# A change to a kernel

A Trainium2 kernel in raw Bass. Each change is traced through the code before it is run; then its result is given, and at the end why.

## The inputs

From the reference program:

~~~python
kernel_name = 'mk_adaln_ffn_d1_seqx_r4_ede8f9'
_drawn_inputs = setup_inputs
def setup_inputs(seed: int=0):
    np.random.seed(seed)
    _w = jnp.asarray
    def _rec_inputs():
        import jax
        import jax.numpy as jnp
        _rk = jax.random.key(seed)
        x = -0.000125 + 0.9999 * jax.random.normal(jax.random.fold_in(_rk, 1), (32, 256, 256), jnp.float32)
        _lenS = 256 - jax.random.randint(jax.random.fold_in(_rk, 7), (32,), 0, max(1, 256 // 4) + 1, jnp.int32)
        _lenS2 = 256 - jax.random.randint(jax.random.fold_in(_rk, 8), (32,), 0, max(1, 256 // 4) + 1, jnp.int32)
        cond_1024 = 0.00513981 + 1.0024 * jax.random.normal(jax.random.fold_in(_rk, 11), (32, 256), jnp.float32)
        return (x, cond_1024)
    x, cond_1024 = _rec_inputs()
    def _L0_cond_setup():
        import jax, jax.numpy as jnp
        import numpy as np
        IN_FEATURES = 256
        OUT_FEATURES = 256
        BATCH = 32
        SEQ = 256
        EPS = 1e-08
        key = jax.random.key(seed)
        k1, k2, k3 = jax.random.split(key, 3)
        Efou = jax.random.normal(k1, (BATCH, SEQ, IN_FEATURES), dtype=jnp.float32)
        y = jax.random.normal(k2, (BATCH, IN_FEATURES), dtype=jnp.float32)
        weight = jax.random.normal(k3, (IN_FEATURES, OUT_FEATURES), dtype=jnp.float32)
        return {'Efou': Efou, 'y': y, 'weight': weight}
    _L0_cond_all = _L0_cond_setup()
    _L0_cond_in = {k: v for k, v in _L0_cond_all.items() if k in ('weight',)}
    del _L0_cond_all
    def _L0_ffn_setup():
        import jax, jax.numpy as jnp
        import numpy as np
        B, S, D = (4, 512, 256)
        EXP = 4
        H = EXP * D
        E = 8
        TOP_K = 2
        key = jax.random.key(seed)
        ks = jax.random.split(key, 8)
        scale1 = 1.0 / np.sqrt(D)
        scale2 = 1.0 / np.sqrt(H)
        x = jax.random.normal(ks[0], (B, S, D), dtype=jnp.float32)
        W1 = jax.random.uniform(ks[1], (E, D, H), jnp.float32, -scale1, scale1)
        b1 = jax.random.uniform(ks[2], (E, H), jnp.float32, -scale1, scale1)
        W2 = jax.random.uniform(ks[3], (E, H, D), jnp.float32, -scale2, scale2)
        b2 = jax.random.uniform(ks[4], (E, D), jnp.float32, -scale2, scale2)
        Wr = jax.random.uniform(ks[5], (D, E), jnp.float32, -scale1, scale1)
        br = jax.random.uniform(ks[6], (E,), jnp.float32, -scale1, scale1)
        return {'input_emb': x, 'W1': W1, 'b1': b1, 'W2': W2, 'b2': b2, 'Wr': Wr, 'br': br}
    _L0_ffn_all = _L0_ffn_setup()
    _L0_ffn_in = {k: v for k, v in _L0_ffn_all.items() if k in ('W1', 'b1', 'W2', 'b2', 'Wr', 'br')}
    del _L0_ffn_all
    return {'x': x, 'cond_1024': cond_1024, 'L0_cond_weight': _L0_cond_in['weight'], 'L0_ffn_W1': _L0_ffn_in['W1'], 'L0_ffn_b1': _L0_ffn_in['b1'], 'L0_ffn_W2': _L0_ffn_in['W2'], 'L0_ffn_b2': _L0_ffn_in['b2'], 'L0_ffn_Wr': _L0_ffn_in['Wr'], 'L0_ffn_br': _L0_ffn_in['br']}
def setup_inputs(seed=0):
    import zlib
    import numpy as np
    out = dict(_drawn_inputs(seed))
    spreads = {}
    factors = {'L0_ffn_b1': 5.447, 'L0_ffn_b2': 4.419}
    for name, (base, spread) in spreads.items():
        noise = np.random.default_rng([zlib.crc32(name.encode()), seed]).standard_normal(out[name].shape)
        drawn = base * np.exp(spread * noise) if base else spread * noise
        out[name] = jnp.asarray(drawn.astype(out[name].dtype))
    for name, factor in factors.items():
        out[name] = (out[name] * factor).astype(out[name].dtype)
    return out
~~~

## The kernel

This version passes the check below. Parts that the changes do not touch are left out, as marked.

~~~python
import concourse.bass as bass
from concourse import mybir
from contextlib import ExitStack
def bass_adaln_moe_ffn(
    nc: bass.Bass,
    x: bass.AP,
    xT: bass.AP,
    condT: bass.AP,
    w: bass.AP,
    wT: bass.AP,
    wr: bass.AP,
    br: bass.AP,
    experts: bass.AP,
    b1: bass.AP,
    b2: bass.AP,
    slot_weight: bass.AP,
    out: bass.AP,
):
    f32 = mybir.dt.float32
    f32r = mybir.dt.float32r
    bf16 = mybir.dt.bfloat16
    i32 = mybir.dt.int32
    ALU = mybir.AluOpType
    ACT = mybir.ActivationFunctionType
    AX = mybir.AxisListType
    ds = bass.ds
    P = 128
    T, D = x.shape
    DC = D // P
    B = condT.shape[2]
    S = T // B
    ST = S // P
    NT = T // P
    E = br.shape[0]
    HC = b1.shape[2]
    NQ = experts.shape[1]
    CQ = HC // NQ
    QW = experts.shape[3]
    W1Q = DC * CQ * P
    TOPK = 2
    Q = (out.shape[0] - T) // P
    TB = Q * P
    MAXB = (TOPK * T + E * (TB - 1)) // TB
    NSC = MAXB * Q
    NJ = -(-T // TB)
    ZW = D + E
    EPS = 1e-8
    LAG = 2
    NHP = 3
    NHX = 4
    HP = 2
    U = 8
    XG = 2
    NS = 4
    NX = 4
    NZ = 3
    GT = U * ST
    NG = NT // GT
    HT = NT // 2
    N_PICK = 17
    FAR = -3.0e38
    NOWHERE = 1024.0
    JW = 2 * E * 2
    TG = P // JW
    NTG = NT // TG
    HG = NTG // 2
    BG = 512 // P
    NSEG = 2 * E
    NJ1 = T // 2 // TB
    N1 = -(-(TOPK * T // 2 - E * (TB - 1)) // TB)
    NSC1 = N1 * Q
    NB_MIN = -(-TOPK * T // TB)
    HOT = 4
    AHOT = 3
    EARLY_ACT = (4,)
    EARLY_POOL = (1, 3, 5)
    LATE_ACT = (8, 9, 12)
    EARLY_DVE = tuple(g for g in range(HG) if g not in EARLY_ACT + EARLY_POOL)
    LATE_DVE = tuple(g for g in range(HG, NTG) if g not in LATE_ACT)
    INIT = 8
    EARLY_COPIES = 3
    z_rows = nc.dram_tensor("z_rows", (T + TB, ZW), f32, kind="Internal").ap()
    d_rows = nc.dram_tensor("d_rows", (B, ZW), f32, kind="Internal").ap()
    ctx = ExitStack()
    with ctx:
        def sb(name, shape, dt, stack=ctx):
            return stack.enter_context(nc.sbuf_tensor(name, shape, dt))
        def sem(name):
            return ctx.enter_context(nc.semaphore(name))
        idx_all = sb("idx_all", [P, NSC + Q], i32)
        idx_early = sb("idx_early", [P, NSC1], i32)
# ... lines 92 to 98 left out
        b1_all = sb("b1_all", [P, E, HC], f32)
        b2_all = sb("b2_all", [P, E, D], f32)
        ident = sb("ident", [P, P], f32)
        ident_r = sb("ident_r", [P, P], f32r)
# ... lines 103 to 109 left out
        raw = [sb(f"raw{k}", [P, QW], f32) for k in range(NQ)]
        w_hi = [sb(f"w_hi{k}", [P, QW], f32r) for k in range(NQ // 2)]
        w_lo = [sb(f"w_lo{k}", [P, QW], f32r) for k in range(NQ // 2)]
        z_row = sb("z_row", [P, Q, ZW], f32)
        r_next = sb("r_next", [P, Q], f32)
        r_cur = sb("r_cur", [P, Q], f32)
        cond_sb = sb("cond_sb", [P, DC, B], f32)
# ... lines 117 to 137 left out
        before = sb("before", [P, P], bf16)
# ... lines 139 to 163 left out
        steps = sb("steps", [P, NJ], f32)
        blocks = sb("blocks", [P, MAXB + 1], f32)
        ended = sb("ended", [P, MAXB + 1], f32)
        row_no = sb("row_no", [P, 1], f32)
        iota_row = sb("iota_row", [P, P], bf16)
        iota_col = sb("iota_col", [P, NSC], f32)
        weight_j = sb("weight_j", [P, NTG], f32)
# ... lines 171 to 175 left out
        work = ExitStack()
        tie_late = sb("tie_late", [P, HT, E], f32, work)
        rest_late = sb("rest_late", [P, HT, E], f32, work)
        rank_late = sb("rank_late", [P, HT, E], f32, work)
        over_late = sb("over_late", [P, 2, TOPK, HT], f32, work)
        col_hot = sb("col_hot", [P, NTG, NSC], bf16, work)
        past_late = sb("past_late", [P, MAXB + 1, NSEG], f32, work)
        work.close()
        z_once = sb("z_once", [P, GT, ZW], f32)
        z_of_group = (z_all[:, GT:2 * GT, :], z_once[:], z_all[:, 0:GT, :], z_all[:, GT:2 * GT, :])
# ... lines 186 to 195 left out
        stage_b = ExitStack()
# ... lines 197 to 199 left out
        h_hi = [sb(f"h_hi{i}", [P, TB], f32r, stage_b) for i in range(NHX)]
        h_lo = [sb(f"h_lo{i}", [P, TB], f32r, stage_b) for i in range(NHX)]
        z_hi = sb("z_hi", [P, DC, TB], f32r, stage_b)
        z_lo = sb("z_lo", [P, DC, TB], f32r, stage_b)
        y = sb("y", [P, Q, D], f32, stage_b)
        b2_r = sb("b2_r", [P, Q, D], f32, stage_b)
        hot = sb("hot", [P, TOPK, HT, 2, E, 2], bf16, stage_b)
        column = [sb(f"column{o}", [P, E, NT], f32, stage_b) for o in range(2)]
        at_first = sb("at_first", [P, E, NT], f32, stage_b)
        col_of = sb("col_of", [P, NT, 2, E, 2], bf16, stage_b)
        row_hot = [sb(f"row_hot{g}", [P, TG, TOPK, P], bf16, stage_b) for g in range(HOT)]
# ... lines 211 to 216 left out
        psum = ctx.enter_context(nc.psum_tensor("psum", [P, 8, 512], f32))
# ... lines 218 to 231 left out
        h_ps = [bank[i] for i in range(HP)]
        y_ps = [bank[NHP + q] for q in range(Q)]
# ... lines 234 to 262 left out
        s_init = sem("s_init")
# ... lines 264 to 281 left out
        s_part = sem("s_part")
# ... lines 283 to 292 left out
        s_idxg = sem("s_idxg")
        s_idxp = sem("s_idxp")
        s_get = sem("s_get")
        s_put = sem("s_put")
        s_zt = sem("s_zt")
        s_zhi = sem("s_zhi")
        s_zlo = sem("s_zlo")
        s_rnext = sem("s_rnext")
# ... lines 301 to 304 left out
        s_hhi = sem("s_hhi")
        s_hlo = sem("s_hlo")
        s_h2 = sem("s_h2")
        s_y = sem("s_y")
        N_CONST = 20
        N_INPUTS = 4
        N_BIAS = 2
        N_EARLY = 2
        N_BLOCKS = 5
        def back(c):
            return NHP if c >= NHP else c + 1 + (HC - 1 - c) % NHP
        def by_tile(a):
            return a.rearrange("p e n -> p n e")
        def blocks_of(eng):
            eng.wait_ge(s_blocks, N_BLOCKS)
            return eng.value_load(n_blocks[0:1, 0:1], min_val=NB_MIN, max_val=MAXB)
        def last_of(eng):
            return eng.value_load(n_blocks[0:1, 1:2], min_val=NB_MIN - 1, max_val=MAXB - 1)
        def row_hot_at(g):
            if g in LATE_DVE:
                n = LATE_DVE.index(g)
                return row_hot[n][:] if n < HOT else row_hot3[n - HOT][:]
            if g in EARLY_DVE:
                return row_hot[EARLY_DVE.index(g)][:]
            if g in EARLY_POOL:
                return row_hot3[EARLY_POOL.index(g)][:]
            return row_hot2[(EARLY_ACT + LATE_ACT).index(g) % AHOT][:]
        def is_early(b):
            return isinstance(b, int) and b < N1
        def expert_of(eng, b):
            if is_early(b):
                eng.wait_ge(s_early, N_EARLY)
                return eng.value_load(early_expert[0:1, b:b + 1], min_val=0, max_val=E - 1)
            if isinstance(b, int):
                eng.wait_ge(s_blocks, N_BLOCKS)
            return eng.value_load(block_expert[0:1, ds(b, 1)], min_val=0, max_val=E - 1)
        def segment_of(eng, b):
            if is_early(b):
                return eng.value_load(early_expert[0:1, b:b + 1], min_val=0, max_val=E - 1)
            return eng.value_load(block_segment[0:1, ds(b, 1)], min_val=0, max_val=NSEG - 1)
        block = ctx.enter_context(nc.Block())
        @block.sync
        def _(sp):
            sp.dma_start(cond_sb[:], condT).then_inc(s_in, 16)
            sp.dma_start(w_sb[:], w.rearrange("(c p) o -> p c o", p=P)).then_inc(s_in, 16)
            sp.dma_start(wT_sb[:], wT.rearrange("(c p) i -> p c i", p=P)).then_inc(s_in, 16)
            sp.dma_start(wr_sb[:], wr.rearrange("(c p) e -> p c e", p=P)).then_inc(s_in, 16)
            for g in range(U // XG):
                sp.dma_start(x_buf[:, g], xT[:, :, g * XG * S:(g + 1) * XG * S]).then_inc(s_x[g], 16)
            def copy_x(i):
                rows = T // INIT
                sp.dma_start(out[ds(i * rows, rows), :], x[ds(i * rows, rows), :]).then_inc(s_init, 16)
            def store_z(g):
                sp.wait_ge(s_pick, (g + 1) * N_PICK)
                sp.dma_start(z_rows[ds(g * GT * P, GT * P), :].rearrange("(n p) z -> p n z", p=P),
                             z_of_group[g]).then_inc(s_zst[g], 16)
            def load_weights(e, k):
                sp.dma_start(raw[k][:], experts[e, k]).then_inc(s_raw[k], 16)
            def load_x(i, g):
                sp.wait_ge(s_xs, ((i - 1) * U + (g + 1) * XG) * DC)
                sp.dma_start(x_buf[:, g], xT[:, :, ds((i * U + g * XG) * S, XG * S)]).then_inc(s_x[g], 16)
# ... lines 366 to 371 left out
            def load_d(i):
                if i >= 2:
                    sp.wait_ge(s_z, (i - 1) * U)
                sp.dma_start(d_rep[:, i % 2].rearrange("p b z -> p (b z)"),
                             d_rows[i * U:(i + 1) * U, :].rearrange("(a b) z -> a (b z)", a=1)
                             .to_broadcast([P, U * ZW])).then_inc(s_drep[i], 16)
# ... lines 378 to 393 left out
            for k in range(NQ):
                load_weights(0, k)
            sp.dma_start(b1_all[:], b1).then_inc(s_expert_bias, 16)
            sp.dma_start(b2_all[:].rearrange("p e d -> p (e d)"),
                         b2.rearrange("(a e) d -> a (e d)", a=1).to_broadcast([P, E * D])).then_inc(s_expert_bias, 16)
            for q in range(Q):
                sp.dma_start(z_rows[T + q * P:T + (q + 1) * P, :], zero[:]).then_inc(s_spare, 16)
            for i in range(1, EARLY_COPIES):
                copy_x(i)
            sp.wait_ge(s_get, 16 * Q)
            for i in range(EARLY_COPIES, INIT):
                copy_x(i)
            sp.wait_ge(s_early, N_EARLY)
            for g in range(1, NSEG):
                if g == E + 1:
                    sp.wait_ge(s_blocks, N_BLOCKS)
                b = sp.value_load(blocks_to[0:1, g - 1:g], min_val=0, max_val=MAXB)
                for k in range(NQ):
                    sp.wait_ge(s_raw[k], g * 16)
                    sp.wait_ge(s_wlo, b * NQ + k + 1)
                    load_weights(g % E, k)
            sp.wait_ge(s_init, INIT * 16)
        @block.gpsimd
        def _(pool):
# ... lines 418 to 447 left out
            def x_lo_of(b):
                pool.wait_ge(s_xhi, b + 1)
                pool.tensor_tensor(out=x_lo[b % NX][:], in0=x_s[b % NS][:], in1=x_hi[b % NX][:].bitcast(f32),
                                   op=ALU.subtract).then_inc(s_xlo, 1)
            def router_columns(b):
                if b >= 2:
                    pool.wait_ge(s_zps, b - 1)
                pool.tensor_copy(w_m[b % 2][:, :, :, D:ZW], m_all[:, :, :, b * E:(b + 1) * E]).then_inc(s_wm, 1)
            for b in range(B):
                x_lo_of(b)
# ... lines 458 to 468 left out
            def fetch(b, index, rows):
                for q in range(Q):
                    pool.indirect_dma_start(
                        out=z_row[:, q, :], out_offset=None, in_=rows,
                        in_offset=bass.IndirectOffsetOnAxis(ap=index[:, b * Q + q:b * Q + q + 1], axis=0)
                    ).then_inc(s_get, 16)
            def rows_written():
                for g in range(2, NG):
                    pool.wait_ge(s_zst[g], 16)
            def gather(b):
                pool.tensor_copy(idx_get[:], idx_all[:, ds(b * Q, Q)]).then_inc(s_idxg, 1)
                pool.wait_ge(s_spare, Q * 16)
                pool.wait_ge(s_idxg, b - 1)
                for q in range(Q):
                    pool.indirect_dma_start(
                        out=z_row[:, q, :], out_offset=None, in_=z_rows,
                        in_offset=bass.IndirectOffsetOnAxis(ap=idx_get[:, q:q + 1], axis=0)).then_inc(s_get, 16)
            def row_free(b):
                pool.wait_ge(s_zt, b + 1)
                pool.wait_ge(s_rnext, b + 1)
            def y_ready(b):
                pool.wait_ge(s_y, (b + 1) * Q)
                pool.wait_ge(s_put, (b + 1) * (16 * Q))
            def put_early(b):
                for q in range(Q):
                    pool.indirect_dma_start(
                        out=out, out_offset=bass.IndirectOffsetOnAxis(ap=idx_early[:, b * Q + q:b * Q + q + 1], axis=0),
                        in_=y[:, q, :], in_offset=None, compute_op=ALU.add).then_inc(s_put, 16)
            def scatter_add(b):
                pool.tensor_copy(idx_put[:], idx_all[:, ds(b * Q, Q)]).then_inc(s_idxp, 1)
                pool.wait_ge(s_init, INIT * 16)
                pool.wait_ge(s_idxp, b + 1)
                for q in range(Q):
                    pool.indirect_dma_start(
                        out=out, out_offset=bass.IndirectOffsetOnAxis(ap=idx_put[:, q:q + 1], axis=0),
                        in_=y[:, q, :], in_offset=None, compute_op=ALU.add).then_inc(s_put, 16)
            pool.memset(idx_get[:], 0).then_inc(s_idxg, N1 - 1)
            pool.memset(idx_put[:], 0).then_inc(s_idxp, N1 - 1)
            pool.wait_ge(s_idxg, N1 - 1)
            pool.wait_ge(s_idxp, N1 - 1)
            pool.wait_ge(s_zst[0], 16)
            pool.wait_ge(s_zst[1], 16)
            pool.wait_ge(s_idx_early, 1)
            fetch(0, idx_early, z_rows[0:T // 2, :])
            for b in range(N1):
                row_free(b)
                if b + 1 < N1:
                    fetch(b + 1, idx_early, z_rows[0:T // 2, :])
                else:
                    pool.wait_ge(s_idx, 2)
                    rows_written()
                    pool.wait_ge(s_spare, Q * 16)
                    fetch(b + 1, idx_all, z_rows)
                if b == 1:
                    pool.wait_ge(s_init, INIT * 16)
                if b >= 1:
                    y_ready(b - 1)
# ... lines 526 to 539 left out
        def _(act):
# ... lines 541 to 543 left out
            def x_s_of(b):
                if b % XG == 0:
                    act.wait_ge(s_x[b % U // XG], (b // U + 1) * 16)
                for c in range(DC):
                    act.activation(x_s[b % NS][:, c, :],
                                   x_buf[:, b % U // XG, c, (b % XG) * S:(b % XG + 1) * S],
                                   ACT.Copy, scale=ys[:, c, b:b + 1]).then_inc(s_xs, 1)
            def x_hi_of(b):
                act.wait_ge(s_xs, (b + 1) * DC)
                act.activation(x_hi[b % NX][:], x_s[b % NS][:], ACT.Copy).then_inc(s_xhi, 1)
# ... lines 554 to 568 left out
            def aways(n, r, g, half):
                if half == 0 and n >= 1:
                    act.wait_ge(s_rowhot2, n)
                for t in range(half * TG // 2, (half + 1) * TG // 2):
                    for k in range(TOPK):
                        act.activation(away[:, t, k, :], iota_row[:], ACT.Abs,
                                       bias=neg_row[:, k, (g - r * HG) * TG + t:(g - r * HG) * TG + t + 1]
                                       ).then_inc(s_away, 1)
            def row_hot_of(n):
                if n >= AHOT:
                    act.wait_ge(s_part, (EARLY_ACT + LATE_ACT)[n - AHOT] + 1)
                act.wait_ge(s_away, (n + 1) * TG * TOPK)
                act.activation(row_hot2[n % AHOT][:], away[:], ACT.Relu, bias=ones[:, 0:1],
                               scale=-1.0).then_inc(s_rowhot2, 1)
            def hot_scaled(r, k):
                act.wait_ge(s_hot, 2 * (r + 1))
                act.activation(hot[:, k, :, 1], hot[:, k, :, 0], ACT.Copy, scale=row_no[:, 0:1]).then_inc(s_hot2, 1)
            def partial_of(g):
                act.wait_ge(s_part, (g // BG + 1) * BG)
                act.activation(partial[:, g * P:(g + 1) * P], part_ps[g // BG][:, (g % BG) * P:(g % BG + 1) * P],
                               ACT.Copy, scale=weight_j[:, g:g + 1]).then_inc(s_psb, 1)
            def col_of_of(r, o, a):
                act.wait_ge(s_column, 2 * r + o + 1)
                tiles = slice(0, NT if r else HT)
                act.activation(col_of[:, tiles, a, :, o], by_tile(column[o][:, :, tiles]), ACT.Copy,
                               bias=float(o)).then_inc(s_colof, 1)
            act.wait_ge(s_bias, N_BIAS * 16)
            act.wait_ge(s_negrow, 1)
# ... lines 597 to 599 left out
                hot_scaled(0, k)
            aways(0, 0, EARLY_ACT[0], 1)
            row_hot_of(0)
            for g in range(BG):
                partial_of(g)
            for o in range(2):
                for a in range(2):
                    col_of_of(0, o, a)
            for g in range(BG, HG):
                partial_of(g)
            def weights_hi(b, k, seg, fresh):
                act.wait_ge(s_raw[k], seg * 16 + 16)
                if not fresh:
                    act.wait_ge(s_h2, (b - 1) * HC + (k + 1) * CQ)
                act.activation(w_hi[k][:], raw[k][:], ACT.Copy).then_inc(s_whi, 1)
            def z_hi_of(b, fresh):
                act.wait_ge(s_zt, b + 1)
                if not fresh:
                    act.wait_ge(s_h1, b * HC)
                for c in range(DC):
                    act.activation(z_hi[:, c, :], zt_ps[c][:, 0:TB], ACT.Copy).then_inc(s_zhi, 1)
            def second_half(b, c):
                if (b, c) == (0, 7):
# ... lines 623 to 628 left out
                                      z_of_group[g]).then_inc(s_zst[g], 16)
                if (b, c) == (5, 6):
                    act.wait_ge(s_negrow, 2)
                    aways(1, 1, LATE_ACT[0], 0)
                if (b, c) == (5, 7):
                    aways(1, 1, LATE_ACT[0], 1)
                if b == 6 and c in (0, 2):
                    hot_scaled(1, c // 2)
                if (b, c) == (6, 3):
                    row_hot_of(1)
                if (b, c) == (6, 6):
                    aways(2, 1, LATE_ACT[1], 0)
                if (b, c) == (6, 7):
                    aways(2, 1, LATE_ACT[1], 1)
                if (b, c) == (7, 3):
                    row_hot_of(2)
                if (b, c) == (7, 6):
                    aways(3, 1, LATE_ACT[2], 0)
                if (b, c) == (7, 7):
                    aways(3, 1, LATE_ACT[2], 1)
                if (b, c) == (8, 3):
                    row_hot_of(3)
                if b in (8, 9) and c in (0, 2):
                    g = HG + (b - 8) * BG + c
                    partial_of(g)
# ... lines 654 to 659 left out
            def block_of_act(b, fresh):
# ... lines 661 to 664 left out
                for c in range(HC):
                    act.wait_ge(s_h1, b * HC + c + 1)
                    if not (fresh and c < NHP):
                        act.wait_ge(s_hlo, b * HC + c + 1 - back(c))
                    act.activation(h[c % NHP][:], h_ps[c % HP][:, 0:TB], ACT.Relu,
                                   bias=b1_all[:, ds(e, 1), c]).then_inc(s_relu, 1)
                    if c == 0:
                        weights_hi(b, 2, seg, fresh)
                    if c == 1:
                        act.wait_ge(s_rcur, b + 1)
                        for q in range(Q):
                            act.activation(b2_r[:, q, :], b2_all[:, ds(e, 1), :].rearrange("p a d -> p (a d)"),
                                           ACT.Copy, scale=r_cur[:, q:q + 1]).then_inc(s_b2r, 1)
                    if c == 2:
                        weights_hi(b, 3, seg, fresh)
# ... lines 680 to 698 left out
        def _(dve):
            done = {}
            def step(ins, s):
                done[s.name] = done.get(s.name, 0) + 1
                ins.then_inc(s, 1)
                dve.wait_ge(s, done[s.name])
# ... lines 705 to 739 left out
            def z_of(b):
                dve.wait_ge(s_zps, b + 1)
                g, u = b // U, b % U
                if u == 0:
                    dve.wait_ge(s_drep[g], 16)
                if b == (NG - 1) * U:
                    dve.wait_ge(s_zst[0], 16)
                dve.tensor_tensor(out=z_of_group[g][:, u * ST:(u + 1) * ST, :], in0=z_ps[b % NZ],
                                  in1=d_rep[:, g % 2, u:u + 1, :].to_broadcast([P, ST, ZW]), op=ALU.mult).then_inc(s_z, 1)
# ... lines 749 to 762 left out
                def over_e(a):
                    return a[:, 0:width].unsqueeze(2).to_broadcast([P, width, E])
# ... lines 765 to 812 left out
            PICK = ((1, 2), (3, 4), (5, 6), (7, 8), (9, 10), (11, 12), (13, 14), (15, 16, 17))
            def last(s):
                dve.wait_ge(s, done[s.name])
            def signal(ins, s):
                done[s.name] = done.get(s.name, 0) + 1
                ins.then_inc(s, 1)
            def by_expert(a, n):
                return a.unsqueeze(2).to_broadcast([P, E, n])
            def position(n, r):
# ... lines 822 to 861 left out
                if n in (10, 11):
                    if r:
                        dve.wait_ge(s_part, HG)
                    o = 11 - n
                    dve.tensor_tensor(out=hot[:, :, :, 0, :, o], in0=picks[:, :, half, :],
# ... lines 867 to 871 left out
            def row_hot_of(r, g):
                if r:
                    dve.wait_ge(s_part, HG)
                t = (g - r * HG) * TG
                dve.tensor_tensor(out=row_hot_at(g).rearrange("p t k r -> p k t r"),
                                  in0=iota_row[:].unsqueeze(1).unsqueeze(1).to_broadcast([P, TOPK, TG, P]),
                                  in1=(row[:] if r else row_ps)[:, :, t:t + TG].unsqueeze(3).to_broadcast([P, TOPK, TG, P]),
                                  op=ALU.is_equal).then_inc(s_rowhot, 1)
            def full_blocks():
                c1 = incl[0][:, :, HT - 1]
                signal(dve.tensor_tensor(out=more[:, :, 0:NJ1], in0=by_expert(c1, NJ1),
                                         in1=steps[:, 1:NJ1 + 1].unsqueeze(1).to_broadcast([P, E, NJ1]), op=ALU.is_ge), s_block)
                last(s_block)
                signal(dve.tensor_reduce(full_e[:], more[:, :, 0:NJ1], AX.X, ALU.add), s_block)
                last(s_block)
                signal(dve.tensor_tensor_scan(ends[:, 0:E], ones[:, 0:E], full_e[:], 0.0, ALU.mult, ALU.add), s_block)
                dve.tensor_scalar(full_q[:], full_e[:], float(Q), None, ALU.mult).then_inc(s_dec, 1)
                last(s_block)
                signal(dve.tensor_tensor(out=full_from[:], in0=ends[:, 0:E], in1=full_e[:], op=ALU.subtract), s_block)
            def early_tables():
                last(s_block)
                signal(dve.tensor_tensor(out=past[:], in0=blocks[:, 0:N1].unsqueeze(2).to_broadcast([P, N1, E]),
                                         in1=ends[:, 0:E].unsqueeze(1).to_broadcast([P, N1, E]), op=ALU.is_ge), s_block)
                dve.tensor_copy(blocks_to[:, 0:E], ends[:, 0:E]).then_inc(s_early, 1)
                last(s_block)
                signal(dve.tensor_reduce(ended[:, 0:N1], past[:], AX.X, ALU.add), s_block)
                for k in range(NQ):
                    dve.memset(began[:, k:k + 1], 0.0).then_inc(s_wlo, 1)
                last(s_block)
                dve.tensor_copy(early_expert[:], ended[:, 0:N1]).then_inc(s_early, 1)
            def first_column(r):
                tiles = slice(0, NT if r else HT)
                n = NT if r else HT
                last(s_block)
                last(s_place)
                signal(dve.scalar_tensor_tensor(out=at_first[:, :, tiles], in0=by_expert(full_from[:], n), scalar=float(Q),
                                                in1=col_i[:, :, tiles], op0=ALU.mult, op1=ALU.add), s_block)
            def beyond(r, o):
                tiles = slice(0, NT if r else HT)
                n = NT if r else HT
                if r:
                    dve.wait_ge(s_colof, 4)
                dve.wait_ge(s_dec, 1)
                signal(dve.scalar_tensor_tensor(out=column[o][:, :, tiles], in0=col_i[:, :, tiles], scalar=float(o),
                                                in1=by_expert(full_q[:], n), op0=ALU.add, op1=ALU.is_ge), s_block)
            def early_column(o):
                last(s_block)
                dve.scalar_tensor_tensor(out=column[o][:, :, 0:HT], in0=column[o][:, :, 0:HT], scalar=NOWHERE,
                                         in1=at_first[:, :, 0:HT], op0=ALU.mult, op1=ALU.add).then_inc(s_column, 1)
            def late_jump(o):
                last(s_block)
                signal(dve.tensor_tensor(out=column[o][:], in0=column[o][:], in1=by_expert(jump[:], NT), op=ALU.mult), s_block)
            def late_column(o):
                last(s_block)
                dve.tensor_tensor(out=column[o][:], in0=column[o][:], in1=at_first[:], op=ALU.add).then_inc(s_column, 1)
# ... lines 927 to 961 left out
                early_column(o)
            row_hot_of(0, EARLY_DVE[2])
            row_hot_of(0, EARLY_DVE[3])
            early_tables()
            dve.wait_ge(s_colps, 1)
            step(dve.tensor_copy(col_j[:, 0:HG], col_ps[:, 0:HG]), s_colj)
            dve.tensor_tensor(out=col_hot_early[:], in0=iota_col[:, 0:NSC1].unsqueeze(1).to_broadcast([P, HG, NSC1]),
                              in1=col_j[:, 0:HG].unsqueeze(2).to_broadcast([P, HG, NSC1]),
                              op=ALU.is_equal).then_inc(s_colhot, 1)
            dve.wait_ge(s_tab, 1)
            dve.tensor_scalar(idx_early[:], table_ps[:, 0:NSC1], -1.0, None, ALU.add).then_inc(s_idx_early, 1)
            def second_half(n):
                if n <= N_PICK:
# ... lines 975 to 1059 left out
                if n == 59:
                    last(s_block)
                    dve.scalar_tensor_tensor(out=idx_all[:, 0:NSC], in0=free_id[:], scalar=-1.0, in1=table_ps,
                                             op0=ALU.add, op1=ALU.add).then_inc(s_idx, 1)
                    dve.tensor_scalar(idx_all[:, NSC:NSC + Q], spare[:, NSC:NSC + Q], -1.0, None, ALU.add).then_inc(s_idx, 1)
            TURN = {2: (1, 2), 6: (3, 4), 7: (5,)}
            def weights_lo(b, k):
                dve.wait_ge(s_whi, b * NQ + k + 1)
                dve.tensor_tensor(out=w_lo[k][:], in0=raw[k][:], in1=w_hi[k][:].bitcast(f32),
                                  op=ALU.subtract).then_inc(s_wlo, 1)
            def z_lo_of(b):
                for c in range(DC):
                    dve.wait_ge(s_zhi, b * DC + c + 1)
                    dve.tensor_tensor(out=z_lo[:, c, :], in0=zt_ps[c][:, 0:TB], in1=z_hi[:, c, :].bitcast(f32),
                                      op=ALU.subtract).then_inc(s_zlo, 1)
            def take_weights(b, fresh):
                e = expert_of(dve, b)
                dve.wait_ge(s_get, (b + 1) * (16 * Q))
                if not fresh:
                    dve.wait_ge(s_rcur, b)
                dve.tensor_copy(r_next[:], z_row[:, :, ds(e + D, 1)].rearrange("p q a -> p (q a)")).then_inc(s_rnext, 1)
            def y_of(b):
                dve.wait_ge(s_h2, (b + 1) * HC)
                dve.wait_ge(s_b2r, (b + 1) * Q)
                dve.wait_ge(s_put, (b + 1) * (16 * Q))
                for q in range(Q):
                    dve.scalar_tensor_tensor(out=y[:, q, :], in0=y_ps[q][:, 0:D], scalar=r_cur[:, q:q + 1],
                                             in1=b2_r[:, q, :], op0=ALU.mult, op1=ALU.add).then_inc(s_y, 1)
            def weights_of_block(b, fresh):
                dve.wait_ge(s_rnext, b + 1)
                if not fresh:
                    dve.wait_ge(s_y, b * Q)
                dve.tensor_copy(r_cur[:], r_next[:]).then_inc(s_rcur, 1)
            def block_of_dve(b, fresh):
                if not fresh:
                    y_of(b - 1)
                weights_of_block(b, fresh)
                for c in range(HC):
                    i = c % NHX
                    dve.wait_ge(s_relu, b * HC + c + 1)
                    if not (fresh and c < NHX):
                        dve.wait_ge(s_h2, b * HC + c + 1 - NHX)
                    dve.tensor_copy(h_hi[i][:], h[c % NHP][:]).then_inc(s_hhi, 1)
                    dve.wait_ge(s_hhi, b * HC + c + 1)
                    dve.tensor_tensor(out=h_lo[i][:], in0=h[c % NHP][:], in1=h_hi[i][:].bitcast(f32),
                                      op=ALU.subtract).then_inc(s_hlo, 1)
                    if c == 1:
                        weights_lo(b, 2)
                    if c == 3:
                        weights_lo(b, 3)
                    if c == (HC - 2 if fresh else 3):
                        take_weights(b + 1, False)
                    if c == 4:
                        weights_lo(b + 1, 0)
                    if c == 5:
                        weights_lo(b + 1, 1)
                    if is_early(b):
                        for t in TURN.get(c, ()):
                            second_half(b * 5 + t)
                z_lo_of(b + 1)
# ... lines 1120 to 1130 left out
        def _(pe):
# ... lines 1132 to 1164 left out
            def ranks(r):
                half = chosen[:, :, r * HT:(r + 1) * HT]
                pe.wait_ge(s_chosen, r + 2)
                pe.matmul(rank_ps, before[:], half, start=True, stop=True).then_inc(s_rank, 1)
                pe.matmul(total_ps, ones_bf[:], half, start=True, stop=True).then_inc(s_rank, 1)
# ... lines 1170 to 1191 left out
            def columns(r):
                pe.wait_ge(s_colof, 4 * (r + 1))
                for g in range(NTG if r else HG):
                    ins = pe.matmul(col_ps[:, g:g + 1],
                                    col_of[:, g * TG:(g + 1) * TG].rearrange("p t s e o -> p (t s e o)"),
                                    ident_bf[:, 0:1], start=True, stop=True)
                ins.then_inc(s_colps, 1)
            def table(r):
                groups, width = (NTG, NSC) if r else (HG, NSC1)
                pe.wait_ge(s_colhot, 1 + 4 * r)
                for g in range(groups):
                    pe.wait_ge(s_psb, g + 1)
                    ins = pe.matmul(table_ps[:, 0:width], partial[:, g * P:(g + 1) * P], (col_hot if r else col_hot_early)[:, g, :],
                                    start=(g == 0), stop=(g == groups - 1))
                ins.then_inc(s_tab, 1)
# ... lines 1207 to 1225 left out
                if (b, c) == (11, 2):
                    table(1)
            def transpose_z(b):
                pe.wait_ge(s_get, (b + 1) * (16 * Q))
                for c in range(DC):
                    for q in range(Q):
                        ins = pe.transpose(zt_ps[c][:, q * P:(q + 1) * P].bitcast(f32r),
                                           z_row[:, q, c * P:(c + 1) * P].bitcast(f32r), ident_r[:])
                ins.then_inc(s_zt, 1)
            def w1(part, c, dc):
                o = dc * CQ * P + (c % CQ) * P
                return part[c // CQ][:, o:o + P]
            def w2(part, c):
                o = W1Q + (c % CQ) * D
                return part[c // CQ][:, o:o + D]
            def first_product(b, c, fresh):
                if c % CQ == 0:
                    pe.wait_ge(s_wlo, (b + 1) * NQ + c // CQ + 1)
                if not (fresh and c < HP):
                    pe.wait_ge(s_relu, b * HC + c + 1 - HP)
                hp = h_ps[c % HP][:, 0:TB]
                for dc in range(DC):
# ... lines 1248 to 1253 left out
            def second_product(b, c, fresh):
                pe.wait_ge(s_hlo, b * HC + c + 1)
                if c == 0 and not fresh:
                    pe.wait_ge(s_y, b * Q)
                for q in range(Q):
                    hi = h_hi[c % NHX][:, q * P:(q + 1) * P]
                    lo = h_lo[c % NHX][:, q * P:(q + 1) * P]
                    yp = y_ps[q][:, 0:D]
                    pe.matmul(yp, hi, w2(w_hi, c), start=(c == 0), stop=False)
                    pe.matmul(yp, hi, w2(w_lo, c), start=False, stop=False)
                    ins = pe.matmul(yp, lo, w2(w_hi, c), start=False, stop=(c == HC - 1))
                ins.then_inc(s_h2, 1)
            def block_of_pe(b, fresh):
                for c in range(HC):
                    if c == (HC - 1 if fresh else 2):
                        transpose_z(b + 1)
                    first_product(b, c, fresh)
                    if c >= LAG:
                        second_product(b, c - LAG, fresh)
                    if is_early(b):
                        second_half(b, c)
                for c in range(HC - LAG, HC):
                    second_product(b, c, fresh)
# ... lines 1277 to 1282 left out
def kernel(**inputs):
# ... lines 1284 to 1287 left out
    P = 128
    Q = 3
    a = {k: _np.asarray(v) for k, v in inputs.items()}
    x = a["x"]
    B, S, D = x.shape
    w = a["L0_cond_weight"]
    W1, W2 = a["L0_ffn_W1"], a["L0_ffn_W2"]
    E, _, H = W1.shape
    HC, DC, NQ = H // P, D // P, 4
# ... lines 1297 to 1310 left out
    NT = B * S // P
    JW = 4 * E
# ... lines 1313 to 1317 left out
    args = [nc.dram_tensor(k, v.shape, _mybir.dt.from_np(v.dtype), kind="ExternalInput").ap()
            for k, v in arrays.items()]
    out = nc.dram_tensor("out", (B * S + Q * P, D), _mybir.dt.from_np(x.dtype), kind="ExternalOutput").ap()
# ... lines 1321 to 1324 left out
~~~

## The check

Each version is built for the chip and then run in the instruction-level simulator with its race detector on. The run must end, and the outputs must be finite and agree with the reference within bounds. A version can fail by a data race, a semaphore race, a deadlock, NaN or inf, wrong values, a read of memory that it has not written, or a refusal by the build. The simulator fills memory that was never written with NaN and refuses most reads of bytes that still belong to an earlier tile.

## Change 1, to the kernel above

~~~diff
--- before.py
+++ after.py
@@ -72,8 +72,9 @@
     NB_MIN = -(-TOPK * T // TB)
     HOT = 4
     AHOT = 3
-    EARLY_ACT = (4,)
-    EARLY_POOL = (1, 3, 5)
+    EARLY_ACT = (2, 5)
+    EARLY_POOL = (3,)
+    ACT_HI = (3, 6, 7)
     LATE_ACT = (8, 9, 12)
     EARLY_DVE = tuple(g for g in range(HG) if g not in EARLY_ACT + EARLY_POOL)
     LATE_DVE = tuple(g for g in range(HG, NTG) if g not in LATE_ACT)
@@ -110,7 +111,7 @@
         raw = [sb(f"raw{k}", [P, QW], f32) for k in range(NQ)]
         w_hi = [sb(f"w_hi{k}", [P, QW], f32r) for k in range(NQ // 2)]
         w_lo = [sb(f"w_lo{k}", [P, QW], f32r) for k in range(NQ // 2)]
-        z_row = sb("z_row", [P, Q, ZW], f32)
+        z_row = [sb(f"z_row{i}", [P, Q, ZW], f32) for i in range(2)]
         r_next = sb("r_next", [P, Q], f32)
         r_cur = sb("r_cur", [P, Q], f32)
         cond_sb = sb("cond_sb", [P, DC, B], f32)
@@ -164,6 +165,7 @@
         steps = sb("steps", [P, NJ], f32)
         blocks = sb("blocks", [P, MAXB + 1], f32)
         ended = sb("ended", [P, MAXB + 1], f32)
+        skipped = sb("skipped", [P, 1], f32)
         row_no = sb("row_no", [P, 1], f32)
         iota_row = sb("iota_row", [P, P], bf16)
         iota_col = sb("iota_col", [P, NSC], f32)
@@ -179,6 +181,7 @@
         rank_late = sb("rank_late", [P, HT, E], f32, work)
         over_late = sb("over_late", [P, 2, TOPK, HT], f32, work)
         col_hot = sb("col_hot", [P, NTG, NSC], bf16, work)
+        y_other = sb("y_other", [P, Q, D], f32, work)
         past_late = sb("past_late", [P, MAXB + 1, NSEG], f32, work)
         work.close()
         z_once = sb("z_once", [P, GT, ZW], f32)
@@ -201,7 +204,7 @@
         h_lo = [sb(f"h_lo{i}", [P, TB], f32r, stage_b) for i in range(NHX)]
         z_hi = sb("z_hi", [P, DC, TB], f32r, stage_b)
         z_lo = sb("z_lo", [P, DC, TB], f32r, stage_b)
-        y = sb("y", [P, Q, D], f32, stage_b)
+        y = [sb("y0", [P, Q, D], f32, stage_b), y_other]
         b2_r = sb("b2_r", [P, Q, D], f32, stage_b)
         hot = sb("hot", [P, TOPK, HT, 2, E, 2], bf16, stage_b)
         column = [sb(f"column{o}", [P, E, NT], f32, stage_b) for o in range(2)]
@@ -293,6 +296,8 @@
         s_idxg = sem("s_idxg")
         s_idxp = sem("s_idxp")
         s_get = sem("s_get")
+        s_get_early = [sem(f"s_get_early{i}") for i in range(2)]
+        s_hhi_act = sem("s_hhi_act")
         s_put = sem("s_put")
         s_zt = sem("s_zt")
         s_zhi = sem("s_zhi")
@@ -325,12 +330,23 @@
                 n = LATE_DVE.index(g)
                 return row_hot[n][:] if n < HOT else row_hot3[n - HOT][:]
             if g in EARLY_DVE:
-                return row_hot[EARLY_DVE.index(g)][:]
+                return row_hot[EARLY_DVE.index(g) % HOT][:]
             if g in EARLY_POOL:
                 return row_hot3[EARLY_POOL.index(g)][:]
             return row_hot2[(EARLY_ACT + LATE_ACT).index(g) % AHOT][:]
         def is_early(b):
             return isinstance(b, int) and b < N1
+        def row_of(b):
+            return z_row[b % 2] if is_early(b) else z_row[0]
+        def y_at(b):
+            return y[b % 2] if isinstance(b, int) and b < N1 - 1 else y[0]
+        def rows_here(eng, b):
+            if is_early(b):
+                eng.wait_ge(s_get_early[b % 2], (b // 2 + 1) * (16 * Q))
+            else:
+                eng.wait_ge(s_get, (b + 1) * (16 * Q))
+        def act_hi(b, c):
+            return isinstance(b, int) and b < N1 - 1 and c in ACT_HI
         def expert_of(eng, b):
             if is_early(b):
                 eng.wait_ge(s_early, N_EARLY)
@@ -400,8 +416,10 @@
                 sp.dma_start(z_rows[T + q * P:T + (q + 1) * P, :], zero[:]).then_inc(s_spare, 16)
             for i in range(1, EARLY_COPIES):
                 copy_x(i)
-            sp.wait_ge(s_get, 16 * Q)
+            for i in range(2):
+                sp.wait_ge(s_get_early[i], 16 * Q)
             for i in range(EARLY_COPIES, INIT):
+                sp.wait_ge(s_init, (i - 1) * 16)
                 copy_x(i)
             sp.wait_ge(s_early, N_EARLY)
             for g in range(1, NSEG):
@@ -469,9 +487,9 @@
             def fetch(b, index, rows):
                 for q in range(Q):
                     pool.indirect_dma_start(
-                        out=z_row[:, q, :], out_offset=None, in_=rows,
+                        out=row_of(b)[:, q, :], out_offset=None, in_=rows,
                         in_offset=bass.IndirectOffsetOnAxis(ap=index[:, b * Q + q:b * Q + q + 1], axis=0)
-                    ).then_inc(s_get, 16)
+                    ).then_inc(s_get_early[b % 2] if is_early(b) else s_get, 16)
             def rows_written():
                 for g in range(2, NG):
                     pool.wait_ge(s_zst[g], 16)
@@ -481,7 +499,7 @@
                 pool.wait_ge(s_idxg, b - 1)
                 for q in range(Q):
                     pool.indirect_dma_start(
-                        out=z_row[:, q, :], out_offset=None, in_=z_rows,
+                        out=z_row[0][:, q, :], out_offset=None, in_=z_rows,
                         in_offset=bass.IndirectOffsetOnAxis(ap=idx_get[:, q:q + 1], axis=0)).then_inc(s_get, 16)
             def row_free(b):
                 pool.wait_ge(s_zt, b + 1)
@@ -493,7 +511,7 @@
                 for q in range(Q):
                     pool.indirect_dma_start(
                         out=out, out_offset=bass.IndirectOffsetOnAxis(ap=idx_early[:, b * Q + q:b * Q + q + 1], axis=0),
-                        in_=y[:, q, :], in_offset=None, compute_op=ALU.add).then_inc(s_put, 16)
+                        in_=y_at(b)[:, q, :], in_offset=None, compute_op=ALU.add).then_inc(s_put, 16)
             def scatter_add(b):
                 pool.tensor_copy(idx_put[:], idx_all[:, ds(b * Q, Q)]).then_inc(s_idxp, 1)
                 pool.wait_ge(s_init, INIT * 16)
@@ -501,20 +519,22 @@
                 for q in range(Q):
                     pool.indirect_dma_start(
                         out=out, out_offset=bass.IndirectOffsetOnAxis(ap=idx_put[:, q:q + 1], axis=0),
-                        in_=y[:, q, :], in_offset=None, compute_op=ALU.add).then_inc(s_put, 16)
+                        in_=y[0][:, q, :], in_offset=None, compute_op=ALU.add).then_inc(s_put, 16)
             pool.memset(idx_get[:], 0).then_inc(s_idxg, N1 - 1)
             pool.memset(idx_put[:], 0).then_inc(s_idxp, N1 - 1)
+            pool.memset(skipped[:], 0.0).then_inc(s_get, N1 * 16 * Q)
             pool.wait_ge(s_idxg, N1 - 1)
             pool.wait_ge(s_idxp, N1 - 1)
             pool.wait_ge(s_zst[0], 16)
             pool.wait_ge(s_zst[1], 16)
             pool.wait_ge(s_idx_early, 1)
             fetch(0, idx_early, z_rows[0:T // 2, :])
+            fetch(1, idx_early, z_rows[0:T // 2, :])
             for b in range(N1):
                 row_free(b)
-                if b + 1 < N1:
-                    fetch(b + 1, idx_early, z_rows[0:T // 2, :])
-                else:
+                if b + 2 < N1:
+                    fetch(b + 2, idx_early, z_rows[0:T // 2, :])
+                if b + 1 == N1:
                     pool.wait_ge(s_idx, 2)
                     rows_written()
                     pool.wait_ge(s_spare, Q * 16)
@@ -600,11 +620,14 @@
                 hot_scaled(0, k)
             aways(0, 0, EARLY_ACT[0], 1)
             row_hot_of(0)
-            for g in range(BG):
-                partial_of(g)
+            aways(1, 0, EARLY_ACT[1], 0)
+            aways(1, 0, EARLY_ACT[1], 1)
+            row_hot_of(1)
             for o in range(2):
                 for a in range(2):
                     col_of_of(0, o, a)
+            for g in range(BG):
+                partial_of(g)
             for g in range(BG, HG):
                 partial_of(g)
             def weights_hi(b, k, seg, fresh):
@@ -629,25 +652,25 @@
                                       z_of_group[g]).then_inc(s_zst[g], 16)
                 if (b, c) == (5, 6):
                     act.wait_ge(s_negrow, 2)
-                    aways(1, 1, LATE_ACT[0], 0)
+                    aways(2, 1, LATE_ACT[0], 0)
                 if (b, c) == (5, 7):
-                    aways(1, 1, LATE_ACT[0], 1)
+                    aways(2, 1, LATE_ACT[0], 1)
                 if b == 6 and c in (0, 2):
                     hot_scaled(1, c // 2)
                 if (b, c) == (6, 3):
-                    row_hot_of(1)
+                    row_hot_of(2)
                 if (b, c) == (6, 6):
-                    aways(2, 1, LATE_ACT[1], 0)
+                    aways(3, 1, LATE_ACT[1], 0)
                 if (b, c) == (6, 7):
-                    aways(2, 1, LATE_ACT[1], 1)
+                    aways(3, 1, LATE_ACT[1], 1)
                 if (b, c) == (7, 3):
-                    row_hot_of(2)
+                    row_hot_of(3)
                 if (b, c) == (7, 6):
-                    aways(3, 1, LATE_ACT[2], 0)
+                    aways(4, 1, LATE_ACT[2], 0)
                 if (b, c) == (7, 7):
-                    aways(3, 1, LATE_ACT[2], 1)
+                    aways(4, 1, LATE_ACT[2], 1)
                 if (b, c) == (8, 3):
-                    row_hot_of(3)
+                    row_hot_of(4)
                 if b in (8, 9) and c in (0, 2):
                     g = HG + (b - 8) * BG + c
                     partial_of(g)
@@ -666,6 +689,10 @@
                     act.wait_ge(s_h1, b * HC + c + 1)
                     if not (fresh and c < NHP):
                         act.wait_ge(s_hlo, b * HC + c + 1 - back(c))
+                    if act_hi(b, c):
+                        act.wait_ge(s_h2, b * HC + c + 1 - NHX)
+                        act.activation(h_hi[c % NHX][:], h_ps[c % HP][:, 0:TB], ACT.Relu,
+                                       bias=b1_all[:, ds(e, 1), c]).then_inc(s_hhi_act, 1)
                     act.activation(h[c % NHP][:], h_ps[c % HP][:, 0:TB], ACT.Relu,
                                    bias=b1_all[:, ds(e, 1), c]).then_inc(s_relu, 1)
                     if c == 0:
@@ -872,6 +899,8 @@
             def row_hot_of(r, g):
                 if r:
                     dve.wait_ge(s_part, HG)
+                elif EARLY_DVE.index(g) >= HOT:
+                    dve.wait_ge(s_part, EARLY_DVE[EARLY_DVE.index(g) - HOT] + 1)
                 t = (g - r * HG) * TG
                 dve.tensor_tensor(out=row_hot_at(g).rearrange("p t k r -> p k t r"),
                                   in0=iota_row[:].unsqueeze(1).unsqueeze(1).to_broadcast([P, TOPK, TG, P]),
@@ -962,6 +991,7 @@
                 early_column(o)
             row_hot_of(0, EARLY_DVE[2])
             row_hot_of(0, EARLY_DVE[3])
+            row_hot_of(0, EARLY_DVE[4])
             early_tables()
             dve.wait_ge(s_colps, 1)
             step(dve.tensor_copy(col_j[:, 0:HG], col_ps[:, 0:HG]), s_colj)
@@ -1074,16 +1104,16 @@
                                       op=ALU.subtract).then_inc(s_zlo, 1)
             def take_weights(b, fresh):
                 e = expert_of(dve, b)
-                dve.wait_ge(s_get, (b + 1) * (16 * Q))
+                rows_here(dve, b)
                 if not fresh:
                     dve.wait_ge(s_rcur, b)
-                dve.tensor_copy(r_next[:], z_row[:, :, ds(e + D, 1)].rearrange("p q a -> p (q a)")).then_inc(s_rnext, 1)
+                dve.tensor_copy(r_next[:], row_of(b)[:, :, ds(e + D, 1)].rearrange("p q a -> p (q a)")).then_inc(s_rnext, 1)
             def y_of(b):
                 dve.wait_ge(s_h2, (b + 1) * HC)
                 dve.wait_ge(s_b2r, (b + 1) * Q)
-                dve.wait_ge(s_put, (b + 1) * (16 * Q))
+                dve.wait_ge(s_put, (b if isinstance(b, int) and b < N1 - 1 else b + 1) * (16 * Q))
                 for q in range(Q):
-                    dve.scalar_tensor_tensor(out=y[:, q, :], in0=y_ps[q][:, 0:D], scalar=r_cur[:, q:q + 1],
+                    dve.scalar_tensor_tensor(out=y_at(b)[:, q, :], in0=y_ps[q][:, 0:D], scalar=r_cur[:, q:q + 1],
                                              in1=b2_r[:, q, :], op0=ALU.mult, op1=ALU.add).then_inc(s_y, 1)
             def weights_of_block(b, fresh):
                 dve.wait_ge(s_rnext, b + 1)
@@ -1091,6 +1121,7 @@
                     dve.wait_ge(s_y, b * Q)
                 dve.tensor_copy(r_cur[:], r_next[:]).then_inc(s_rcur, 1)
             def block_of_dve(b, fresh):
+                given = sum(act_hi(b - 1, c) for c in ACT_HI) if isinstance(b, int) and b >= 1 else 0
                 if not fresh:
                     y_of(b - 1)
                 weights_of_block(b, fresh)
@@ -1099,8 +1130,13 @@
                     dve.wait_ge(s_relu, b * HC + c + 1)
                     if not (fresh and c < NHX):
                         dve.wait_ge(s_h2, b * HC + c + 1 - NHX)
-                    dve.tensor_copy(h_hi[i][:], h[c % NHP][:]).then_inc(s_hhi, 1)
-                    dve.wait_ge(s_hhi, b * HC + c + 1)
+                    if act_hi(b, c):
+                        dve.wait_ge(s_hhi_act, b * len(ACT_HI) + ACT_HI.index(c) + 1)
+                        given += 1
+                    else:
+                        dve.tensor_copy(h_hi[i][:], h[c % NHP][:]).then_inc(s_hhi, 1 + given)
+                        given = 0
+                        dve.wait_ge(s_hhi, b * HC + c + 1)
                     dve.tensor_tensor(out=h_lo[i][:], in0=h[c % NHP][:], in1=h_hi[i][:].bitcast(f32),
                                       op=ALU.subtract).then_inc(s_hlo, 1)
                     if c == 1:
@@ -1226,11 +1262,11 @@
                 if (b, c) == (11, 2):
                     table(1)
             def transpose_z(b):
-                pe.wait_ge(s_get, (b + 1) * (16 * Q))
+                rows_here(pe, b)
                 for c in range(DC):
                     for q in range(Q):
                         ins = pe.transpose(zt_ps[c][:, q * P:(q + 1) * P].bitcast(f32r),
-                                           z_row[:, q, c * P:(c + 1) * P].bitcast(f32r), ident_r[:])
+                                           row_of(b)[:, q, c * P:(c + 1) * P].bitcast(f32r), ident_r[:])
                 ins.then_inc(s_zt, 1)
             def w1(part, c, dc):
                 o = dc * CQ * P + (c % CQ) * P
~~~

### Trace

1. Hunks in order.
- Constants: EARLY_ACT (2,5), EARLY_POOL (3,), new ACT_HI (3,6,7).
- `z_row` becomes two buffers.
- `skipped` is added, [P,1].
- `y_other` goes into the `work` stack, and `y` becomes [y0, y_other].
- Semaphores `s_get_early[0..1]` and `s_hhi_act` are added.
- Helpers: `row_hot_at` takes `% HOT`; `row_of`, `y_at`, `rows_here`, `act_hi` are new.
- SP: waits on both `s_get_early`, plus a throttle on `s_init`.
- Pool: fetch runs two ahead, puts use `y_at`, and a memset adds N1*16*Q to `s_get`.
- ACT: a second early one-hot, partials moved after col_of, late n raised by one, ACT writes `h_hi` for three chunks.
- DVE: fifth early row_hot, `row_of`, `y_at`, `given` accounting on `s_hhi`.
- PE: `transpose_z` uses `rows_here` and `row_of`.

2. Sizes. T=8192, E=8, HC=8, Q=3, TB=384, HT=32, NT=64. N1=ceil((8192-3064)/384)=14. MAXB=50, NSC=150, HG=8, TG=4. A put or fetch adds 48.

3. Early one-hots. EARLY_DVE=(0,1,4,6,7). Does the fifth, g=7, overwrite slot 0 too soon? It uses 4%4=0, last holding g=0, and `dve.wait_ge(s_part, EARLY_DVE[...- HOT] + 1)` waits for 1. If `s_part` counts groups in order, as `partial_of` also assumes, group 0 has been consumed. For ACT the list is (2,5,8,9,12), slots 0,1,2,0,1. n=3 waits for `s_part` 3 and n=4 for 6, the two previous owners. The `s_rowhot2` and `s_away` counts follow n=0..4. These close on the printed counts; the PE body of parts is left out.

4. Moved partials. Partials 0..3 used to precede col_of, and so `columns(0)`. Could `col_ps` share a bank with `part_ps[0]`? The bank layout is left out, so this stays open and carries no weight.

5. Two-deep fetch. Pool issues fetch 0 into z_row[0] and fetch 1 into z_row[1]; after `row_free(b)` it issues fetch b+2. For b=0, fetch 2 needs `s_zt`>=1 and `s_rnext`>=1, both readers of row 0. Block 13 waits for `s_get_early[1]` >= 7*48, the seventh odd fetch. Block 14 goes to z_row[0], whose last user, 12, is freed before `row_free(13)` passes. `rows_here` wants 15*48=720 on `s_get`: 672 from the memset plus 48. The two early fetches in flight have separate semaphores, so neither can fill the other's count. Closed.

6. Two y buffers. Pool's `y_ready(b)` asks (b+1)*48 of `s_put` before put b, so the count carries an initial 48. `y_of(b)` now waits for b*48, that is puts 0..b-2 done, enough for y[b%2]. Put b-1 cannot be issued below b*48, so it cannot meet that wait. Block 13 writes y[0] and waits for 14*48, so put 12, which reads y[0], is done. Closed on the printed lines.

7. `y_other` bytes. Before it in `work`: 1024*3 + 512 + 4800 = 8384; y_other 3072 ends at 11456; past_late 3264 ends at 14720. z_once is 16896, so the area does not grow past it. z_once holds group 1, and Pool's fetches wait on `s_zst[1]`. DVE reaches y_of(1) only through data of those fetches. The overwrite is ordered.

8. SP throttle. `sp.wait_ge(s_init, (i - 1) * 16)` at i=3 asks for 32 while copies 1 and 2 may both be in flight on `s_init`. The Trainium skill's DMA page warns that two DMAs sharing one semaphore can fill each other's counts. Here the wait protects no bytes: copies write disjoint rows, and users wait for `INIT * 16`, the full sum. It is harmless to data, but it resembles an ambiguous wait, so it remains a possible complaint.

9. ACT writing `h_hi`. At c=6, ACT waits for `s_h2` b*8+3, so second_product(b,2), the previous reader of slot 2, is done. PE issues that product at step 4, before first_product(6), so there is no cycle. At c=3 it wants b*8, the previous block's chunk 7. Both activations read the same PSUM chunk before `s_relu`. DVE waits for `s_hhi_act` b*3+index+1, which matches three increments per block. Closed.

10. `s_hhi` counts in DVE. The need: after chunk c of block b, the value should be b*8+c+1, so the wait proves that this chunk's copy finished. Block 0 starts with given=0.
- c=0,1,2: increments of 1, value 3.
- c=3: ACT's chunk, given=1.
- c=4: increment 2, value 5, wait 5, given=0.
- c=5: value 6.
- c=6,7: given becomes 1, then 2, never emitted. The value ends at 6 with two owed.

11. Block 1. `given = sum(act_hi(b - 1, c) for c in ACT_HI)` is 3, since c=3, 6, 7 all qualify. Only 2 are owed; chunk 3 was already credited at c=4. At c=0 the copy increments by 4: value 10 where 9 is right. The wait for 9 still needs that copy, since the value before was 6.

12. Block 1, c=1. `dve.tensor_copy(h_hi[i][:], h[c % NHP][:]).then_inc(s_hhi, 1 + given)` writes h_hi[1]. The next line waits for 1*8+1+1=10, and the value is 10 already. The wait passes before the copy finishes. Then `tensor_tensor` reads `h_hi[i]` as in1 with nothing ordering it after the write. c=2 repeats it: value 11 before, wait 11. Each block to 13 adds one more surplus, so the lead grows to 13 and stays for the later blocks.

13. Does same-engine order cover it? The Trainium skill's Vector engine page says that the drain does not make a same-engine read-after-write safe: a read with no semaphore between can be stale. No other wait lies between the copy and the subtract; `s_relu` and `s_h2` were waited before the copy. The access is unordered on every schedule.

14. Remaining hunks. `skipped` is a legal Pool memset in SBUF, and `transpose_z` keeps its dtype casts. The second `z_row` buffer of about 3 KiB cannot be set against a total, as allocations are left out.

15. Weighing. The surplus on `s_hhi` is certain from block 1, chunk 1, and leaves a write and a read of h_hi[1] unordered. The throttle on `s_init` comes earlier in time but guards no data, so it ranks as the second possibility, as a semaphore race. The forecast is a data race on `h_hi`.

Verdict before the run: it fails with a data race (chance of passing: 5 in 100).

### Result

The version failed with a semaphore race.

~~~text
SemaphoreRace: SP (I-114) waits for semaphore $137 s_init >= 32, which can be met by SP (I-109) (incremented it to 32) and also by SP (I-110) (incremented it to 48): on hardware the wait may pass after either.
~~~

## Trying a fix

Step 8 found it: at i=3 `s_init` >= 32 is met by I-109 (32) or I-110 (48), since the loop asks below the issued sum. The throttle must count every issued copy; waiting before each pair keeps two in flight. Steps 10-12's `given` surplus is mended too: two owed.

~~~diff
--- before.py
+++ after.py
@@ -420,5 +420,6 @@
                 sp.wait_ge(s_get_early[i], 16 * Q)
             for i in range(EARLY_COPIES, INIT):
-                sp.wait_ge(s_init, (i - 1) * 16)
+                if (i - EARLY_COPIES) % 2 == 0:
+                    sp.wait_ge(s_init, i * 16)
                 copy_x(i)
             sp.wait_ge(s_early, N_EARLY)
@@ -1122,5 +1123,5 @@
                 dve.tensor_copy(r_cur[:], r_next[:]).then_inc(s_rcur, 1)
             def block_of_dve(b, fresh):
-                given = sum(act_hi(b - 1, c) for c in ACT_HI) if isinstance(b, int) and b >= 1 else 0
+                given = sum(all(act_hi(b - 1, k) for k in range(c, HC)) for c in range(HC)) if isinstance(b, int) and b >= 1 else 0
                 if not fresh:
                     y_of(b - 1)
~~~

The waits become 48, 80 and 112, each the sum of all copies issued so far, and copies depend on nothing behind them, so no cycle arises. Block 1 now starts with `given` 2: `s_hhi` goes from 6 to 9 at chunk 0, and every later wait needs its own copy. The remaining risk is a hidden fault in the left-out code, such as the PSUM layout behind the moved partials or the PE counts. Chance of passing: 77 in 100.

The patched version stopped with an error in the simulator.

~~~text
RuntimeError: Attempt to update semaphore #172 s_get in software dma but it must start at 0 and instead its value is 672
~~~

### A second try, on top of the first

The first fault is gone: the run no longer stops at `s_init`, and another fault that it hid now shows. The message says that a software DMA updates `s_get`, which has to start at 0, while its value is 672. That is N1*16*Q = 14*48, from `pool.memset(skipped[:], 0.0).then_inc(s_get, N1 * 16 * Q)`, a line of the change. The first indirect DMA on `s_get` is now the fetch of block 14, issued after it; the Trainium skill's DMA page also asks for 0 at first DMA use. Step 5 took the 672 as sound. A repair can leave `s_get` to the DMAs and take the 14 early blocks off in `rows_here`: block 14 then waits for 48, block 15 for 96. `skipped` loses its only printed use.

~~~diff
--- before.py
+++ after.py
@@ -166,5 +166,4 @@
         blocks = sb("blocks", [P, MAXB + 1], f32)
         ended = sb("ended", [P, MAXB + 1], f32)
-        skipped = sb("skipped", [P, 1], f32)
         row_no = sb("row_no", [P, 1], f32)
         iota_row = sb("iota_row", [P, P], bf16)
@@ -345,5 +344,5 @@
                 eng.wait_ge(s_get_early[b % 2], (b // 2 + 1) * (16 * Q))
             else:
-                eng.wait_ge(s_get, (b + 1) * (16 * Q))
+                eng.wait_ge(s_get, (b - (N1 - 1)) * (16 * Q))
         def act_hi(b, c):
             return isinstance(b, int) and b < N1 - 1 and c in ACT_HI
@@ -524,5 +523,4 @@
             pool.memset(idx_get[:], 0).then_inc(s_idxg, N1 - 1)
             pool.memset(idx_put[:], 0).then_inc(s_idxp, N1 - 1)
-            pool.memset(skipped[:], 0.0).then_inc(s_get, N1 * 16 * Q)
             pool.wait_ge(s_idxg, N1 - 1)
             pool.wait_ge(s_idxp, N1 - 1)
~~~

`s_get` now starts at 0 and rises by 48 per block from block 14, and `rows_here`, the only printed wait left on it, asks for just that. Both early semaphores already start at 0. A left-out wait on `s_get` with the old offset would deadlock, and later blocks could still hide a fault in left-out lines. The stop came at the first late fetch, so most early blocks have likely run, which favours a pass. Chance of passing: 85 in 100.

The patched version passed the check.

The run confirms the three mends only together: the throttle, `given` and the `s_get` offset; it was not run on a chip. No run tested `given` alone. They cure the faults and keep the change, giving up a rolling throttle: copies 3 and 4, then 5 and 6, start in pairs once everything before has landed. "The throttle must count every issued copy" is too strong: two semaphores used in turn would also do.

## Why change 1 failed

A wait for at least a count is a semaphore race when an increment that it did not count could meet it in place of one that it counted, and is ordered neither after the wait nor after the increments that it counted. The check enforces this whether or not data depends on the wait; here the wait for 32 comes after three copies are issued, and nothing orders the completions of copies 1 and 2. Before the change no printed wait on `s_init` stood between the copies, and in the printed lines `s_get` was raised by DMAs alone, so it was 0 at its first DMA, as the simulator requires. By the code a chip would not be harmed through the throttle: it protects no bytes, and the printed users of `out` wait for the full sum.

The trace in hindsight. Step 15 went wrong, and step 8 stopped short. Step 8 found the exact wait and truly called it "harmless to data", but left it as "a possible complaint"; step 15 ranked it second because it "guards no data", though it is reached earlier in time. It was assumed that an ambiguous wait matters only when bytes hang on it. The check lists a semaphore race as a failure of its own beside a data race. Issued total 48 against threshold 32, with nothing ordering copies 1 and 2, settled it before the run.

Steps 10 to 13 recount correctly: 6 after block 0, then 10 where 9 is right. That fault is real in the code, but no run showed it.

Step 5 wrote "Closed" without the DMA page's rule that a DMA semaphore "must be 0 at first DMA use". It counted the memset's 672 towards 720 and asked only whether the sum fits, not what `s_get` holds when its first DMA is issued. The first try's run stopped on just that. Step 14 judged only whether the memset of `skipped` is legal and passed over its increment.

To carry over. When a wait is added on a semaphore shared by several DMAs in flight, compare its threshold with the total already issued: a lower threshold is a semaphore race for this checker, even if no data depends on it, when an increment that it does not count could meet it in place of one that it counts, and is ordered neither after the wait nor after the increments that it counts. Check too that nothing raises a software DMA's semaphore before its first DMA.
